# Graph convolution with nearest-node selection and routed expert feed-forward layer

A Trainium2 kernel in raw Bass, and a series of changes to it. Each change is traced through the code, then its result is given.

The kernel is written per engine, and semaphore counts order the engines. For the aggregation, the scalar engine stages edge indices into `idx_ring`, the Pool engine gathers four tiles per group from `z_table` into eight `gath` slots, and the vector engine builds one-hot selections in four `sel` slots. The tensor engine's `group` multiplies each group's gathered rows by its selection into one of four `agg_bank` entries, and the vector engine's `add_group` adds the result into `agg`. A repair path, taken when `n_bad` is above zero, reprocesses groups window by window. A convolution, a normalisation, a gate and the expert layers follow, and several buffers share bytes of one `arena` at different times.

## The inputs

The reference program's inputs, by name, type and shape:

~~~text
x: float32 [12500, 256]
src: int32 [200000]
dst: int32 [200000]
L0_gnn_r: float32 [1, 256]
L0_gnn_W: float32 [256, 256]
L0_gnn_y: int32 [1]
L0_ffn_gate_w: float32 [256, 8]
L0_ffn_gate_b: float32 [8]
L0_ffn_w1: float32 [8, 256, 1024]
L0_ffn_b1: float32 [8, 1024]
L0_ffn_w2: float32 [8, 1024, 256]
L0_ffn_b2: float32 [8, 256]
~~~

## The kernel

This version passes the check below. Parts that the changes do not touch are left out, as marked.

~~~python
import concourse.bass as bass
from concourse import mybir
from contextlib import ExitStack
F32, I32, BF16 = mybir.dt.float32, mybir.dt.int32, mybir.dt.bfloat16
ALU = mybir.AluOpType
ACT = mybir.ActivationFunctionType
AX = mybir.AxisListType
P = 128
def build(nc, x, src, dst, gnn_r, gnn_w, yidx, gate_w, gate_b, w1, b1, w2, b2, out):
    N, D = x.shape
    E = src.shape[0]
    KD = D // P
    NW = -(-N // P)
    LAST = N - (NW - 1) * P
    EPS = 1e-5
    TOPK = 7
    SELF_W = 2.0
    GT = 4
    TILES = -(-E // (P * 16)) * 16
    GROUPS = TILES // GT
    EB = -(-TILES // P)
    FULL = E // P
    FB = FULL // P
    PAD_DST = 16384
    FAR = 1048576.0
    TOP_BASE = float((NW - 1) * P)
    HSTEPS = TILES // 16
    GS = 8
    SR = 4
    IR = 4
    SPIN = 10
    STEPS = TILES // 16
    PAIRS = NW // 2
    ZC = 14
    NZC = NW // ZC
    U = ZC // 2
    NU = NW // U
    DVE_WIN = (NZC - 1) * U
    DVE_NORM = [i for i in range(ZC) if i % 3 == 1]
    ACT_NORM = [i for i in range(ZC) if i % 3 != 1]
    ACT_WIN = NW - DVE_WIN
    NE = gate_w.shape[1]
    F = w1.shape[2]
    FT = F // P
    CAP = max(1, -(-N * 5 // (4 * NE)))
    SLOTS = NE * CAP
    XW = 2 * D + 2
    TOK, GATE = 2 * D, 2 * D + 1
    CR = 2 * P
    NCH = -(-CAP // CR)
    CHUNKS = [(c, min(CR, CAP - c)) for c in range(0, CAP, CR)]
    PC = 2 * NCH
    XSLOTS = 4
    FB2 = FT // 2
    assert PC % XSLOTS == 0 and NCH % 2 == 0 and FB2 == 4 and KD == 2
    ARENA = 20096
    ctx = ExitStack()
    with ctx:
        def sb(name, shape, dt=F32):
            return ctx.enter_context(nc.sbuf_tensor(name, shape, dt))
        def sem(name):
            return ctx.enter_context(nc.semaphore(name))
        def dram(name, shape, dt=F32):
            return nc.dram_tensor(name, shape, dt, kind="Internal").ap()
        bank = [ctx.enter_context(nc.psum_tensor(f"bank{i}", [P, 512], F32)) for i in range(8)]
        up_bank = [bank[2], bank[3], bank[6], bank[7]]
        def turn_bank(j):
            return j if j < 6 else 2
# ... lines 69 to 97 left out
        def carve(shape, dt=F32):
            size = 1
            for n in shape:
                size *= n
            words = size if dt != BF16 else size // 2
            flat = arena[:, at[0]:at[0] + words]
            at[0] += words
            assert at[0] <= ARENA, (at[0], ARENA)
            if dt != F32:
                flat = flat.bitcast(dt)
            if len(shape) == 1:
                return flat
            names = "abcd"[:len(shape)]
            return flat.rearrange(f"p ({' '.join(names)}) -> p {' '.join(names)}", **dict(zip(names[1:], shape[1:])))
# ... lines 112 to 121 left out
        at[0] = GS * GT * D
        src_idx = carve([EB * P], I32)
        dst_f = carve([EB * P])
        lo_b = carve([EB * P], BF16)
        hi_b = carve([EB * P], BF16)
        rel_b = carve([EB * P], BF16)
        here = at[0]
        oh_lo = carve([2, 16, P], BF16)
        oh_hi = carve([2, 16, NW], BF16)
        at[0] = here
        stage_f2 = carve([EB, P])
        at[0] = here
        near_row = carve([8 * P])[0:1, :]
        at[0] = here
        cross_row = carve([TILES])[0:1, :]
        at[0] = here
        sel = carve([SR, GT, P])
        at[0] = here + (2 * 16 * (P + NW)) // 2
        idx_ring = carve([IR, 16], I32)
        bn1 = carve([NW, 6])
        last_i = carve([EB], I32)
        last_low = carve([EB], I32)
        last_lo = carve([16], BF16)
        last_hi = carve([16], BF16)
        first_ring = carve([2, U], I32)
        at[0] = 0
        first_rows = carve([2, U, P])
        is_less = carve([U, P])
        diff = carve([2, U, KD, P])
        at[0] = here + GT * P * 2
        z_stat = carve([U, KD, P])
        z_back = carve([2, D])
        at[0] = here + (2 * 16 * (P + NW)) // 2
        at[0] += IR * 16
        grp_far = carve([GROUPS])
        at[0] = 0
        w1_sb = carve([2, KD, F])
        w2_sb = carve([2, FT, D])
        b2_rows = carve([NE, D])
        gnnw_sb = carve([KD, D])
        gatew_sb = carve([KD, NE])
        b1_cols = carve([NE * FT])
        turn = at[0]
        x_tile = carve([U, D])
        agg_stat = carve([U, KD, P])
        at[0] = turn
        h_tile = carve([U, KD, P])
        h_feat = carve([U, KD, P])
        bn = carve([NW, 6])
        gate_l = carve([NW, NE])
        gate_e = carve([NW, NE])
        gate_t = carve([NW, NE])
        pick = carve([NW, NE])
        b1_rows = carve([P])
        at[0] = turn
        h_send = carve([ZC, XW])
        send_idx = carve([2, ZC // 2], I32)
        at[0] = turn
        xs_rows = carve([XSLOTS, 2, XW])
        xs_feat = carve([2, KD, CR])
# ... lines 182 to 200 left out
        EDGE_TURNS = [(i, b, min(4, EB - b)) for i in range(2) for b in range(0, EB, 4)]
# ... lines 202 to 246 left out
        S = {}
# ... lines 248 to 267 left out
        def _(sp):
# ... lines 269 to 272 left out
            for i, e in enumerate((dst, src)):
# ... lines 274 to 276 left out
                sp.dma_start(stage_i[rows:rows + 1, i, FB, 0:E - FULL * P],
                             e[FULL * P:E].rearrange("(r e) -> r e", r=1)).then_inc(S["edges_in"], 16)
            sp.dma_start(y_i[:, :], yidx.rearrange("(a b) -> a b", a=1).to_broadcast([P, 1])).then_inc(S["y_in"], 16)
            sp.dma_start(r_rows[:, :], gnn_r.to_broadcast([P, D])).then_inc(S["r_in"], 16)
            def load_nodes(c):
                a, b = c * ZC, min((c + 1) * ZC, NW - 1)
                for k in range(KD):
                    sp.dma_start(nodes[:, k, a:b, :], x_win[:, k, a:b, :]).then_inc(x_chunk[c], 16)
# ... lines 285 to 295 left out
            def load_weights(e, j, small=False):
                sp.dma_start(w1_sb[:, j, :, :], w1[bass.ds(e, 1), :, :].rearrange("o (k p) f -> p (o k) f", p=P)).then_inc(S[f"w_in{j}"], 16)
                sp.dma_start(w2_sb[:, j, :, :], w2[bass.ds(e, 1), :, :].rearrange("o (t p) d -> p (o t) d", p=P)).then_inc(S[f"w_in{j}"], 16)
# ... lines 299 to 307 left out
            sp.dma_start(gatew_sb, gate_w.rearrange("(k p) e -> p k e", p=P)).then_inc(S["w_small"], 16)
            sp.dma_start(gateb_sb[:, :], gate_b.rearrange("(o e) -> o e", o=1).to_broadcast([P, NE])).then_inc(S["w_small"], 16)
            sp.dma_start(b1_rows[0:NE * FT, :], b1.rearrange("e (t c) -> (e t) c", c=P)).then_inc(S["w_small"], 16)
            sp.dma_start(b2_rows, b2.rearrange("(o e) d -> o e d", o=1).to_broadcast([P, NE, D])).then_inc(S["w_small"], 16)
            def load_x(w, j):
                sp.dma_start(x_tile[:, j, :], x[bass.ds(w * P, P), :]).then_inc(S[f"xt_in{j}"], 16)
# ... lines 314 to 333 left out
            def load_chunk(e, c, slot):
                c0, n = CHUNKS[c]
                full = n // P
                sp.dma_start(xs_rows[:, slot, 0:full, :],
                             xs[bass.ds(e * CAP + c0, full * P), :].rearrange("(t p) d -> p t d", p=P)).then_inc(S[f"xs_in{slot}"], 16)
                if n % P:
                    sp.dma_start(xs_rows[0:n % P, slot, full:full + 1, :],
                                 xs[bass.ds(e * CAP + (c0 + full * P), n % P), :].rearrange("(t p) d -> p t d", t=1)).then_inc(S[f"xs_in{slot}"], 16)
                else:
                    sp.sem_inc(S[f"xs_in{slot}"], 16)
            def load_or_skip(e, c, slot, took):
                with sp.If(took > CHUNKS[c][0]):
                    load_chunk(e, c, slot)
                with sp.Else():
                    sp.sem_inc(S[f"xs_in{slot}"], 32)
# ... lines 349 to 374 left out
        def _(pool):
            nc.gpsimd.memset(stage_i[:, 0, FB, :], PAD_DST).then_inc(S["edges_cleared"], 1)
            nc.gpsimd.memset(stage_i[:, 1, FB:EB, :], 0).then_inc(S["edges_cleared"], 1)
            pool.wait_ge(S["edges_cleared"], 2)
            nc.gpsimd.memset(nodes[64:P, :, NW - 1, :], 0.0).then_inc(S["edges_cleared"], 1)
            pool.wait_ge(S["edges_cleared"], 3)
            nc.gpsimd.iota(iota_i[:, :], [[1, P]], base=0, channel_multiplier=0).then_inc(S["pool_ch"], 1)
            nc.gpsimd.iota(node_i[:, :], [[P, NW]], base=0, channel_multiplier=1).then_inc(S["pool_ch"], 1)
            nc.gpsimd.iota(win_i[:, :], [[P, NW]], base=0, channel_multiplier=0).then_inc(S["pool_ch"], 1)
            nc.gpsimd.memset(zeros[:, :], 0.0).then_inc(S["pool_ch"], 1)
            nc.gpsimd.memset(ones[:, :], 1.0).then_inc(S["pool_ch"], 1)
            nc.gpsimd.memset(neg_half[:, :], -0.5).then_inc(S["pool_ch"], 1)
            pool.wait_ge(S["pool_ch"], 6)
            pool.sem_inc(S["zeroed"], 1)
            nc.gpsimd.tensor_copy(iota_b[:, :], iota_i[:, :]).then_inc(S["consts"], 1)
            nc.gpsimd.tensor_copy(node_id[:, :], node_i[:, :]).then_inc(S["consts"], 1)
            nc.gpsimd.tensor_copy(win_f[:, :], win_i[:, :]).then_inc(S["consts"], 1)
            for m, shifted in ((ident, 0), (down_one, -1), (corner, P - 1)):
                nc.gpsimd.affine_select(out=m[:, :], in_=zeros[:, 0:P], compare_op=ALU.not_equal, fill=1.0,
# ... lines 394 to 397 left out
            pool.wait_ge(S["dst_rows_out"], 16)
            def fetch_first(q, half, first):
                if not first:
                    pool.wait_ge(S["first_used"], q * 2 + (half - 1))
                    pool.sem_inc(S["tick"], 1)
                nc.gpsimd.tensor_copy(first_ring[:, half, :], first_i[:, bass.ds(q * ZC + half * U, U)]).then_inc(S["first_idx"], 1)
                pool.wait_ge(S["first_idx"], q * 2 + (half + 1))
                pool.sem_inc(S["tick"], 1)
                for i in range(U):
                    nc.gpsimd.indirect_dma_start(
                        first_rows[:, half, i, :], None, dst_rows,
                        bass.IndirectOffsetOnAxis(ap=first_ring[:, half, i:i + 1], axis=0)).then_inc(S[f"first_in{half}"], 16)
            fetch_first(0, 0, True)
            fetch_first(0, 1, True)
            with pool.Fori(1, NZC // 2 + 1) as q:
                fetch_first(q, 0, False)
                fetch_first(q, 1, False)
            pool.wait_ge(S["ssum"], 1)
            nc.gpsimd.tensor_tensor(rstd[:, :], var2[:, :], neg_half[:, :], ALU.pow).then_inc(S["pool_ch"], 1)
            pool.wait_ge(S["pool_ch"], 7)
            nc.gpsimd.tensor_tensor(rstd[:, :], rstd[:, :], not_y[:, :], ALU.mult).then_inc(S["pool_ch"], 1)
            pool.wait_ge(S["pool_ch"], 8)
            nc.gpsimd.tensor_tensor(shift[:, :], rstd[:, :], neg_mean[:, :], ALU.mult).then_inc(S["shift_ok"], 1)
            with pool.Fori(NZC // 2 + 1, NZC) as q:
                fetch_first(q, 0, False)
                fetch_first(q, 1, False)
            pool.wait_ge(S["deg_ok"], 1)
            nc.gpsimd.tensor_tensor(dinv[:, :], deg[:, :], neg_half[:, :], ALU.pow).then_inc(S["deg_ok"], 1)
            for c in range(NZC):
                pool.wait_ge(table_out[c], 16 * KD)
            pool.wait_ge(S["dist_ok"], 2 * NZC)
            def gather_body(q, first):
                for half in range(4):
                    pool.wait_ge(S["idx_ok"], q * 4 + (half + 1))
                    pool.sem_inc(S["tick"], 1)
                    for s in range(4):
                        g, slot = half * 4 + s, (half * 4 + s) % GS
                        if not first or g >= GS:
                            pool.wait_ge(S["agg_ps"], q * 16 + (g - GS + 1))
                            pool.sem_inc(S["tick"], 1)
                        for t in range(GT):
                            nc.gpsimd.indirect_dma_start(
                                gath[:, slot, t, :], None, z_table,
                                bass.IndirectOffsetOnAxis(ap=idx_ring[:, half, s * GT + t:s * GT + t + 1], axis=0),
                            ).then_inc(gathered[slot], 16)
            gather_body(0, True)
            with pool.Fori(1, STEPS // 4) as q:
                gather_body(q, False)
            for half in range(STEPS % 4):
                q = STEPS // 4
                pool.wait_ge(S["idx_ok"], q * 4 + (half + 1))
                for s in range(4):
                    g, slot = half * 4 + s, (half * 4 + s) % GS
                    pool.wait_ge(S["agg_ps"], q * 16 + (g - GS + 1))
                    for t in range(GT):
                        nc.gpsimd.indirect_dma_start(
                            gath[:, slot, t, :], None, z_table,
                            bass.IndirectOffsetOnAxis(ap=idx_ring[:, half, s * GT + t:s * GT + t + 1], axis=0),
                        ).then_inc(gathered[slot], 16)
            pool.wait_ge(S["bases"], 1)
            n_bad = pool.value_load(bad_i[0:1, 0:1], min_val=0, max_val=GROUPS)
            with pool.If(n_bad > 0):
                pool.wait_ge(S["agg_ps"], GROUPS)
                with pool.Fori(0, GROUPS) as g:
                    pool.wait_ge(S["rep_free"], g + 1)
                    pool.sem_inc(S["tick"], 1)
                    nc.gpsimd.tensor_copy(idx_ring[:, 0, 0:GT], src_idx[:, bass.ds(g * GT, GT)]).then_inc(S["rep_idx"], 1)
                    pool.wait_ge(S["rep_idx"], g + 1)
                    pool.sem_inc(S["tick"], 1)
                    for t in range(GT):
                        nc.gpsimd.indirect_dma_start(
                            gath[:, 0, t, :], None, z_table,
                            bass.IndirectOffsetOnAxis(ap=idx_ring[:, 0, t:t + 1], axis=0)).then_inc(S["rep_got"], 16)
            pool.wait_ge(S["var_ok"], 1)
            nc.gpsimd.tensor_tensor(rstd2[:, :], var2[:, :], neg_half[:, :], ALU.pow).then_inc(S["var_ok"], 1)
            pool.wait_ge(S["routed"], 1)
            pool.wait_ge(S["rows_zero"], 16 * (SLOTS // P + 1))
            last_row = pool.to_reg(SLOTS - 1)
            HZ = ZC // 2
            def index_half(to, frm, q, half, s_idx):
                nc.gpsimd.tensor_copy(to[:, half, :], frm[:, bass.ds(q * ZC + half * HZ, HZ)]).then_inc(S[s_idx], 1)
                pool.wait_ge(S[s_idx], q * 2 + half + 1)
                pool.sem_inc(S["tick"], 1)
            def send(q, first):
                for half in range(2):
                    if not first:
# ... lines 484 to 516 left out
        def _(act):
            def node_row(w):
                return nodes[:, :, w, :]
# ... lines 520 to 527 left out
            for b in range(2 * NZC):
                act.wait_ge(S["diff_ok"], KD * (b + 1))
                nc.scalar.activation(diff[:, b % 2, :, :, :], diff[:, b % 2, :, :, :], ACT.Square).then_inc(S["square_ok"], 1)
            def z_tile(w, j):
                nc.scalar.activation(z_stat[:, j, :, :], node_row(w), ACT.Copy).then_inc(S["zstat_ok"], 1)
            act.wait_ge(S["z_ok"], 1)
            for i in range(ZC):
                if i >= U:
                    act.wait_ge(S["zT_ps"], i - U + 1)
                z_tile(i, i % U)
            with act.Fori(1, NZC) as q:
                act.wait_ge(S["z_ok"], q + 1)
                act.sem_inc(S["tick"], 1)
                for i in range(ZC):
                    act.wait_ge(S["zT_ps"], q * ZC + (i - U + 1))
                    z_tile(q * ZC + i, i % U)
            act.wait_ge(S["zeroed"], 1)
            ROW_WIN = SLOTS // P
            act.wait_ge(S["dist_ok"], 2 * NZC)
            def stage_indices(s, ring):
                nc.scalar.activation(idx_ring[:, ring, :], src_idx[:, bass.ds(s * 16, 16)], ACT.Copy).then_inc(S["idx_ok"], 1)
            def zero_rows(i):
                act.dma_start(xs[bass.ds(i * P, P), :], zeros[:, :]).then_inc(S["rows_zero"], 16)
            for s in range(IR):
                stage_indices(s, s)
            EARLY = ROW_WIN - 4 * (STEPS // 4 - 1)
            for i in range(EARLY):
                zero_rows(i)
            with act.Fori(1, STEPS // 4) as q:
                for ring in range(IR):
                    act.wait_ge(S["agg_ps"], q * 16 + (4 * ring - 12))
                    act.sem_inc(S["tick"], 1)
                    stage_indices(q * 4 + ring, ring)
                    zero_rows(q * 4 + (ring + EARLY - 4))
            for ring in range(STEPS % 4):
                act.wait_ge(S["agg_ps"], STEPS // 4 * 16 + (4 * ring - 12))
                stage_indices(STEPS // 4 * 4 + ring, ring)
            act.dma_start(xs[ROW_WIN * P:SLOTS, :], zeros[0:SLOTS - ROW_WIN * P, :]).then_inc(S["rows_zero"], 16)
            act.wait_ge(S["fixed"], 1)
            def agg_tile(w, j):
                nc.scalar.activation(agg_stat[:, j, :, :], node_row(w), ACT.Copy).then_inc(S["aggst_ok"], 1)
            for j in range(U):
                agg_tile(j, j)
            with act.Fori(1, NU) as q:
                for j in range(U):
                    act.wait_ge(S["conv_ps"], q * U + (j - U + 1))
                    agg_tile(q * U + j, j)
            act.wait_ge(S["lnb_ok"], 1)
            def norm_tile(to, w, sm):
                nc.scalar.activation(to, node_row(w), ACT.Identity, bias=shift2[:, bass.ds(w, 1)],
                                     scale=rstd2[:, bass.ds(w, 1)]).then_inc(S[sm], 1)
            for i in ACT_NORM:
                if i >= U:
                    act.wait_ge(S["hT_ps"], i - U + 1)
                    act.sem_inc(S["tick"], 1)
                norm_tile(h_tile[:, i % U, :, :], i, "h_ok")
            with act.Fori(1, NZC) as q:
                for i in ACT_NORM:
                    act.wait_ge(S["hT_ps"], q * ZC + (i - U + 1))
                    act.sem_inc(S["tick"], 1)
                    norm_tile(h_tile[:, i % U, :, :], q * ZC + i, "h_ok")
            act.wait_ge(S["gate_in"], 1)
            nc.scalar.activation(gate_e, gate_l, ACT.Exp).then_inc(S["gate_out"], 1)
            act.wait_ge(S["routed"], 1)
            def send_tile(w, s):
                norm_tile(h_send[:, s, 0:D].rearrange("p (k c) -> p k c", k=KD), w, "send_h")
# ... lines 594 to 604 left out
            with act.Fori(0, NE // 2) as q:
                took = [act.value_load(taken_i[0:1, bass.ds(q * 2 + i, 1)], min_val=0, max_val=N) for i in range(2)]
                act.wait_ge(S["hid_ok"], q * (PC * FT) + FT)
                nc.scalar.activation(b1_pair, b1_cols[:, bass.ds(q * (2 * FT), 2 * FT)], ACT.Copy).then_inc(S["b1_now"], 1)
                act.wait_ge(S["b1_now"], q + 1)
                act.sem_inc(S["tick"], 1)
# ... lines 611 to 623 left out
        def _(dve):
            ch = [0]
            def then(ins):
                ch[0] += 1
                ins.then_inc(S["dve_ch"], 1)
                dve.wait_ge(S["dve_ch"], ch[0])
# ... lines 630 to 674 left out
            nc.vector.tensor_tensor(oh_lo[:, 0, 0:EB, :], iota_b[:, :].unsqueeze(1).to_broadcast([P, EB, P]),
                                    last_lo[:, 0:EB].unsqueeze(2).to_broadcast([P, EB, P]), ALU.is_equal).then_inc(S["last_built"], 1)
            nc.vector.tensor_tensor(oh_hi[:, 0, 0:EB, :], iota_b[:, 0:NW].unsqueeze(1).to_broadcast([P, EB, NW]),
                                    last_hi[:, 0:EB].unsqueeze(2).to_broadcast([P, EB, NW]), ALU.is_equal).then_inc(S["last_built"], 1)
            dve.wait_ge(S["starts_ps"], 1)
            then(nc.vector.tensor_copy(last_hist[:, :], bank[5][:, 0:NW]))
# ... lines 681 to 700 left out
            def count_first(q, half):
                w = q * ZC + half * U
                dve.wait_ge(S[f"first_in{half}"], q * (16 * U) + 16 * U)
                nc.vector.tensor_tensor(is_less, first_rows[:, half, :, :],
                                        node_id[:, bass.ds(w, U)].unsqueeze(2).to_broadcast([P, U, P]), ALU.is_lt).then_inc(S["less_ok"], 1)
                dve.wait_ge(S["less_ok"], q * 2 + (half + 1))
                nc.vector.tensor_reduce(n_less[:, bass.ds(w, U)], is_less, AX.X, ALU.add).then_inc(S["first_used"], 1)
                dve.wait_ge(S["first_used"], q * 2 + (half + 1))
# ... lines 709 to 742 left out
            def one_hots(s, j):
                t0 = s * 16
                nc.vector.tensor_tensor(oh_lo[:, j, :, :], iota_b[:, :].unsqueeze(1).to_broadcast([P, 16, P]),
                                        lo_b[:, bass.ds(t0, 16)].unsqueeze(2).to_broadcast([P, 16, P]),
                                        ALU.is_equal).then_inc(S["hist_built"], 1)
                nc.vector.tensor_tensor(oh_hi[:, j, :, :], iota_b[:, 0:NW].unsqueeze(1).to_broadcast([P, 16, NW]),
                                        hi_b[:, bass.ds(t0, 16)].unsqueeze(2).to_broadcast([P, 16, NW]),
                                        ALU.is_equal).then_inc(S["hist_built"], 1)
# ... lines 751 to 776 left out
            for k in range(KD):
                nc.vector.tensor_tensor(nodes[:, k, bass.ds(wy, 1), :], nodes[:, k, bass.ds(wy, 1), :],
                                        r_y[:, k * P:(k + 1) * P].unsqueeze(1), ALU.add).then_inc(S["mem_patched"], 1)
            dve.wait_ge(S["mem_patched"], KD)
            def differ(b):
                if b >= 2:
                    dve.wait_ge(S["dist_ok"], b - 1)
                for k in range(KD):
                    nc.vector.tensor_tensor(diff[:, b % 2, :, k, :], nodes[:, k, b * U:(b + 1) * U, :],
                                            r_rows[:, k * P:(k + 1) * P].unsqueeze(1).to_broadcast([P, U, P]),
                                            ALU.subtract).then_inc(S["diff_ok"], 1)
                if b >= 1:
                    sum_squares(b - 1)
            def sum_squares(b):
                dve.wait_ge(S["square_ok"], b + 1)
                nc.vector.tensor_reduce(dist[:, b * U:(b + 1) * U], diff[:, b % 2, :, :, :], AX.XY, ALU.add).then_inc(S["dist_ok"], 1)
            AHEAD = 3
            for b in range(2 * AHEAD):
# ... lines 795 to 816 left out
            then(nc.vector.tensor_copy(col_fix[:, :], agg[:, :, bass.ds(ycol, 1)].rearrange("p k o -> p (k o)")))
            dve.wait_ge(S["dist_ok"], 2 * NZC)
            then(nc.vector.scalar_tensor_tensor(near[:, :], dist[:, :], -1.0, not_y[:, :], ALU.mult, ALU.mult))
            then(nc.vector.tensor_tensor(near[:, :], near[:, :], invalid[:, :], ALU.add))
# ... lines 821 to 835 left out
            then(nc.vector.tensor_scalar(room[:, :], bank[2][:, 1:2], -1.0, float(TOPK), ALU.mult, ALU.add))
            then(nc.vector.tensor_tensor_scan(tie_scan[:, :], ones[:, 0:NW], bank[3][:, NW:2 * NW], 0.0, ALU.mult, ALU.add))
            then(nc.vector.tensor_tensor(tie_rank[:, :], tie_scan[:, :], bank[3][:, NW:2 * NW], ALU.subtract))
            then(nc.vector.tensor_tensor(tie_rank[:, :], tie_rank[:, :], bank[3][:, 0:NW], ALU.add))
            then(nc.vector.tensor_scalar(tie_rank[:, :], tie_rank[:, :], room[:, 0:1], None, ALU.is_le))
            then(nc.vector.tensor_tensor(chosen[:, :], tied[:, :], tie_rank[:, :], ALU.mult))
            then(nc.vector.tensor_tensor(chosen[:, :], chosen[:, :], above[:, :], ALU.add))
            dve.sem_inc(S["chosen_ok"], 1)
            def select(g, j):
                nc.vector.tensor_tensor(sel[:, j, :, :], iota_b[:, :].unsqueeze(1).to_broadcast([P, GT, P]),
                                        rel_b[:, bass.ds(g * GT, GT)].unsqueeze(2).to_broadcast([P, GT, P]),
                                        ALU.is_equal).then_inc(S["sel_ok"], 1)
            def add_group(g, j, first):
                base = dve.value_load(base_i[0:1, bass.ds(g, 1)], min_val=0, max_val=(NW - 1) * P)
                if not first:
                    dve.wait_ge(S["agg_added"], g)
                dve.wait_ge(S["agg_ps"], g + 1)
                where = agg[:, :, bass.ds(base, P)]
                nc.vector.tensor_tensor(where, where, agg_bank[j][:, 0:D].rearrange("p (k c) -> p k c", k=KD),
                                        ALU.add).then_inc(S["agg_added"], 1)
            for j in range(SR):
                select(j, j)
            add_group(0, 0, True)
            select(SR, 0)
            for j in range(1, SR):
                add_group(j, j, False)
                select(SR + j, j)
            with dve.Fori(1, GROUPS // SR - 1) as q:
                for j in range(SR):
                    add_group(q * SR + j, j, False)
                    select(q * SR + (j + SR), j)
            for j in range(SR):
                add_group(GROUPS - SR + j, j, False)
            dve.wait_ge(S["agg_added"], GROUPS)
            n_bad = dve.value_load(bad_i[0:1, 0:1], min_val=0, max_val=GROUPS)
            with dve.If(n_bad > 0):
                dve.sem_inc(S["rep_bad"], 1)
                dve.wait_ge(S["rep_dst"], 1)
                nc.vector.tensor_scalar(grp_far, bank[4][:, 0:GROUPS], -FAR, FAR, ALU.mult, ALU.add).then_inc(S["rep_bad"], 1)
                dve.wait_ge(S["rep_bad"], 2)
                by_group = dst_f[:, 0:TILES].rearrange("p (g t) -> p g t", t=GT)
                nc.vector.tensor_tensor(by_group, by_group, grp_far.unsqueeze(2).to_broadcast([P, GROUPS, GT]),
                                        ALU.add).then_inc(S["rep_bad"], 1)
                dve.wait_ge(S["rep_bad"], 3)
                with dve.Fori(0, GROUPS) as g:
                    with dve.Fori(0, NW) as w:
                        nc.vector.tensor_scalar(rep_rel[:, :], dst_f[:, bass.ds(g * GT, GT)], win_f[:, bass.ds(w, 1)], None,
                                                ALU.subtract).then_inc(S["rep_relok"], 1)
                        dve.wait_ge(S["rep_relok"], g * NW + (w + 1))
                        nc.vector.tensor_tensor(sel[:, 0, :, :], iota_b[:, :].unsqueeze(1).to_broadcast([P, GT, P]),
                                                rep_rel[:, :].unsqueeze(2).to_broadcast([P, GT, P]),
                                                ALU.is_equal).then_inc(S["rep_sel"], 1)
                        where = agg[:, :, bass.ds(w * P, P)]
                        dve.wait_ge(S["rep_ps"], g * NW + (w + 1))
                        nc.vector.tensor_tensor(where, where, bank[0][:, 0:D].rearrange("p (k c) -> p k c", k=KD),
                                                ALU.add).then_inc(S["rep_added"], 1)
                        dve.wait_ge(S["rep_added"], g * NW + (w + 1))
# ... lines 893 to 899 left out
            def residual(q, j):
                w = q * U + j
                dve.wait_ge(S["conv_ps"], w + 1)
                dve.wait_ge(S[f"xt_in{j}"], q * 16 + 16)
                nc.vector.scalar_tensor_tensor(nodes[:, :, w, :], bank[j][:, 0:D].rearrange("p (k c) -> p k c", k=KD),
                                               dinv[:, bass.ds(w, 1)], x_tile[:, j, :].rearrange("p (k c) -> p k c", k=KD),
                                               ALU.mult, ALU.add).then_inc(S["x1_ok"], 1)
            def stats(q, j):
                dve.wait_ge(S["x1_ok"], q * U + j + 1)
                dve.sem_inc(S["tick"], 1)
                nc.vector.bn_stats(bn[:, bass.ds(q * U + j, 1), :].rearrange("p o s -> p (o s)"),
                                   nodes[:, :, q * U + j, :]).then_inc(S["bn_ok"], 1)
# ... lines 912 to 926 left out
            dve.sem_inc(S["lnb_ok"], 1)
            def feat(w, j, first):
                dve.wait_ge(S["hT_ps"], w + 1)
                if not first:
                    dve.wait_ge(S["logit_ps"], w - U + 1)
                nc.vector.tensor_copy(h_feat[:, j, :, :], bank[turn_bank(j)][:, 0:D].rearrange("p (k c) -> p k c", k=KD)).then_inc(S["hT_ok"], 1)
            def take_logits(step, half):
                dve.wait_ge(S["logit_ps"], step * U + U)
                nc.vector.tensor_copy(gate_l[:, bass.ds(step * U, U), :],
                                      bank[6 + half][:, 0:U * NE].rearrange("p (w e) -> p w e", e=NE)).then_inc(S["gate_taken"], 1)
            def norm_ahead(q, i):
                if i % ZC in DVE_NORM:
                    w = q * ZC + i
                    nc.vector.tensor_scalar(h_tile[:, i % U, :, :], nodes[:, :, w, :], rstd2[:, bass.ds(w, 1)],
                                            shift2[:, bass.ds(w, 1)], ALU.mult, ALU.add).then_inc(S["h_dve"], 1)
            def gate_windows(q, first, last):
                for half in range(2):
                    for j in range(U):
                        feat(q * ZC + (half * U + j), j, first and half == 0)
                        if not (last and half == 1):
                            norm_ahead(q, half * U + j + U)
                    if not (first and half == 0):
                        take_logits(q * 2 + (half - 1), 1 - half)
# ... lines 950 to 957 left out
            def over(ap):
                return ap.unsqueeze(2).to_broadcast([P, NW, NE])
            def per_expert(ap):
                return ap.unsqueeze(1).to_broadcast([P, NW, NE])
# ... lines 962 to 980 left out
            HW = NW // 2
# ... lines 982 to 1004 left out
            dve.sem_inc(S["routed"], 1)
            def send_parts(q, first):
                for half in range(2):
                    if not first:
# ... lines 1009 to 1020 left out
            def feats(q, s, took):
                n = CHUNKS[s % NCH][1]
                with dve.If(took > CHUNKS[s % NCH][0]):
                    dve.wait_ge(S["xT_ps"], q * PC + (s + 2))
                    dve.wait_ge(S["l1_ps"], q * (PC * FB2) + (s + 1) * FB2)
                    nc.vector.tensor_copy(xs_feat[:, s % 2, :, 0:n],
                                          bank[s % 2].rearrange("p (k c) -> p k c", k=KD)[:, :, 0:n]).then_inc(S["xT_ok"], 1)
                with dve.Else():
                    dve.wait_ge(S["xT_ok"], q * PC + (s + 2))
                    dve.sem_inc(S["xT_ok"], 1)
            BIG = 3.4028234e38
            STEPS_ROW = 10
            def slot_free(q, s, slot):
                if s < 2:
                    dve.wait_ge(S["pair_sent"], q + 1)
                else:
                    dve.wait_ge(S[f"out_done{slot}"], q * (16 * NCH) + 16 * (s // 2))
# ... lines 1038 to 1044 left out
                        def step(ins):
                            at_step[0] += 1
                            ins.then_inc(S["row_step"], 1)
                        def done():
                            dve.wait_ge(S["row_step"], q * (2 * PC * STEPS_ROW) + ((2 * s + t) * STEPS_ROW + at_step[0]))
# ... lines 1050 to 1094 left out
        def _(pe):
# ... lines 1096 to 1112 left out
            nc.tensor.matmul(bank[4][:, 0:GROUPS], ones[0:1, :], grp_cmp[0:1, :], start=True, stop=True)
            nc.tensor.matmul(bank[4][0:1, GROUPS:GROUPS + 1], disorder[:, :], ones[:, 0:1], start=True, stop=True).then_inc(S["cmp_ps"], 1)
            pe.wait_ge(S["last_built"], 2)
            for b in range(EB):
# ... lines 1117 to 1134 left out
            def start_window(w, j):
                for k in range(KD):
                    last = nc.tensor.transpose(bank[j][:, k * P:(k + 1) * P], z_stat[:, j, k, :], ident[:, :])
                last.then_inc(S["zT_ps"], 1)
# ... lines 1139 to 1149 left out
                                        start=True, stop=True)
            last.then_inc(S["near_ps"], 1)
            pe.wait_ge(S["near_ok"], 2)
            nc.tensor.matmul(bank[2][:, 0:1], ones[0:1, :], top8[0:1, TOPK - 1:TOPK], start=True, stop=True).then_inc(S["near_ps"], 1)
            pe.wait_ge(S["near_ok"], 3)
            nc.tensor.matmul(bank[2][:, 1:2], ones[:, :], n_above[:, :], start=True, stop=True)
            nc.tensor.matmul(bank[3][:, 0:NW], tri[:, :], tied[:, :], start=True, stop=True)
            nc.tensor.matmul(bank[3][:, NW:2 * NW], ones[:, :], tied[:, :], start=True, stop=True).then_inc(S["near_ps"], 1)
            pe.wait_ge(S["chosen_ok"], 1)
            nc.tensor.matmul(bank[3][:, 0:KD], zeros[:, 0:P], zeros[:, 0:KD], start=True, stop=False)
            def chosen_rows(q):
                for j in range(2):
                    pe.wait_ge(S[f"zb_in{j}"], q * 16 + 16)
                    for k in range(KD):
                        last = nc.tensor.matmul(bank[3][:, k:k + 1], z_back[:, j, k * P:(k + 1) * P], chosen[:, bass.ds(q * 2 + j, 1)],
                                                start=False, stop=False)
                    last.then_inc(S["zb_used"], 1)
            def group(g, q, slot, first):
                j = slot % SR
                pe.wait_ge(S["sel_ok"], g + 1)
                pe.wait_ge(gathered[slot], q * 64 + 64)
                if not first:
                    pe.wait_ge(S["agg_added"], g - (SR - 1))
                for k in range(KD):
                    for t in range(GT):
                        last = nc.tensor.matmul(agg_bank[j][:, k * P:(k + 1) * P], gath[:, slot, t, k * P:(k + 1) * P],
                                                sel[:, j, t, :], start=(t == 0), stop=(t == GT - 1))
                last.then_inc(S["agg_ps"], 1)
                for _ in range(SPIN):
                    nc.tensor.matmul(bank[5][:, :], iota_b[:, :], iota_b[:, :].unsqueeze(1).to_broadcast([P, 4, P]),
                                     start=True, stop=True)
            for slot in range(GS):
                group(slot, 0, slot, slot < SR)
            chosen_rows(0)
            with pe.Fori(1, GROUPS // GS) as q:
                for slot in range(GS):
                    group(q * GS + slot, q, slot, False)
                chosen_rows(q)
            nc.tensor.matmul(bank[3][:, 0:KD], zeros[:, 0:P], zeros[:, 0:KD], start=False, stop=True).then_inc(S["selps"], 1)
            n_bad = pe.value_load(bad_i[0:1, 0:1], min_val=0, max_val=GROUPS)
            with pe.If(n_bad > 0):
                pe.wait_ge(S["rep_bad"], 1)
                nc.tensor.matmul(bank[4][:, 0:GROUPS], ones[0:1, :], grp_bad[0:1, :], start=True, stop=True).then_inc(S["rep_dst"], 1)
                pe.sem_inc(S["rep_free"], 1)
                with pe.Fori(0, GROUPS) as g:
                    pe.wait_ge(S["rep_got"], g * (16 * GT) + 16 * GT)
                    pe.sem_inc(S["tick"], 1)
                    with pe.Fori(0, NW) as w:
                        pe.wait_ge(S["rep_sel"], g * NW + (w + 1))
# ... lines 1199 to 1207 left out
            pe.wait_ge(S["b1_ok"], 1)
            def convolve(w, j, first):
                pe.wait_ge(S["aggst_ok"], w + 1)
                if not first:
                    pe.wait_ge(S["x1_ok"], w - U + 1)
                for k in range(KD):
                    last = nc.tensor.matmul(bank[j][:, 0:D], agg_stat[:, j, k, :], gnnw_sb[:, k, :], start=(k == 0), stop=(k == KD - 1))
                last.then_inc(S["conv_ps"], 1)
            for j in range(U):
                convolve(j, j, True)
            with pe.Fori(1, NU) as q:
                for j in range(U):
                    convolve(q * U + j, j, False)
            def turn_rows(q, i, first):
                w, j = q * ZC + i, i % U
                by, mine = ("h_dve", DVE_NORM) if i % ZC in DVE_NORM else ("h_ok", ACT_NORM)
# ... lines 1224 to 1231 left out
                last.then_inc(S["hT_ps"], 1)
            def logits(q, half, j, first):
                pe.wait_ge(S["hT_ok"], q * ZC + (half * U + j + 1))
                if j == 0 and not first:
                    pe.wait_ge(S["gate_taken"], q * 2 + (half - 1))
                for k in range(KD):
                    last = nc.tensor.matmul(bank[6 + half][:, j * NE:(j + 1) * NE], h_feat[:, j, k, :], gatew_sb[:, k, :],
                                            start=(k == 0), stop=(k == KD - 1))
                last.then_inc(S["logit_ps"], 1)
            def gate_step(q, half, first, last):
                for j in range(U):
                    logits(q, half, j, first)
                    if not last:
                        turn_rows(q, half * U + U + j, False)
# ... lines 1246 to 1255 left out
            HW = NW // 2
# ... lines 1257 to 1261 left out
            def turn_chunk(q, s):
                n = CHUNKS[s % NCH][1]
                pe.wait_ge(S[f"xs_in{s % XSLOTS}"], q * (32 * PC // XSLOTS) + (32 * (s // XSLOTS) + 32))
                pe.wait_ge(S["xT_ok"], q * PC + (s + 1))
                for k in range(KD):
                    for t in range(-(-n // P)):
                        m = min(P, n - t * P)
                        last = nc.tensor.transpose(bank[s % 2][:, k * CR + t * P:k * CR + t * P + m],
                                                   xs_rows[0:m, s % XSLOTS, t, k * P:(k + 1) * P], ident[0:m, 0:m])
                last.then_inc(S["xT_ps"], 1)
            def skip_turn(q, s):
                pe.wait_ge(S["xT_ps"], q * PC + (s + 1))
                pe.sem_inc(S["xT_ps"], 1)
# ... lines 1275 to 1287 left out
            def down(q, s):
                j, n = s // NCH, CHUNKS[s % NCH][1]
                for t in range(2):
                    m = min(P, n - t * P)
                    pe.wait_ge(S["y_ok"], q * (2 * PC) + (2 * s + t + 1))
                    for f in range(FT):
                        if t == 0 and f % 2 == 0:
                            pe.wait_ge(S["hid_ok"], q * (PC * FT) + ((s + 1) * FT + f + 2))
                        last = nc.tensor.matmul(bank[4 + t][0:m, 0:D], hid[:, f, t * P:t * P + m], w2_sb[:, j, f, :],
                                                start=(f == 0), stop=(f == FT - 1))
                    last.then_inc(S["l2_ps"], 1)
# ... lines 1299 to 1302 left out
            def turn_or_skip(q, s, took):
                with pe.If(took > CHUNKS[s % NCH][0]):
                    turn_chunk(q, s)
                with pe.Else():
                    skip_turn(q, s)
# ... lines 1308 to 1325 left out
_INS = ["x", "src", "dst", "L0_gnn_r", "L0_gnn_W", "L0_gnn_y", "L0_ffn_gate_w", "L0_ffn_gate_b",
        "L0_ffn_w1", "L0_ffn_b1", "L0_ffn_w2", "L0_ffn_b2"]
def kernel(**inputs):
# ... lines 1329 to 1333 left out
    for name in _INS:
        v = np.ascontiguousarray(inputs[name])
        arrays[f"in_{name}"] = v
        args.append(nc.dram_tensor(f"in_{name}", v.shape, mybir.dt.from_np(v.dtype), kind="ExternalInput").ap())
    out = nc.dram_tensor("out", arrays["in_x"].shape, F32, kind="ExternalOutput").ap()
# ... lines 1339 to 1342 left out
~~~

## The check

Each version is built for the chip and then run in the instruction-level simulator with its race detector on. The run must end, and the outputs must be finite and agree with the reference within bounds. A version can fail by a data race (a PSUM bank conflict among them), a semaphore race, a deadlock, NaN or inf, wrong values, a read of memory that it has not written, or a refusal by the build. The simulator fills memory that was never written with NaN and refuses most reads of bytes that still belong to an earlier tile.

## Change 1, to the kernel above

~~~diff
--- before.py
+++ after.py
@@ -28,7 +28,6 @@
     GS = 8
     SR = 4
     IR = 4
-    SPIN = 10
     STEPS = TILES // 16
     PAIRS = NW // 2
     ZC = 14
@@ -1175,9 +1174,6 @@
                         last = nc.tensor.matmul(agg_bank[j][:, k * P:(k + 1) * P], gath[:, slot, t, k * P:(k + 1) * P],
                                                 sel[:, j, t, :], start=(t == 0), stop=(t == GT - 1))
                 last.then_inc(S["agg_ps"], 1)
-                for _ in range(SPIN):
-                    nc.tensor.matmul(bank[5][:, :], iota_b[:, :], iota_b[:, :].unsqueeze(1).to_broadcast([P, 4, P]),
-                                     start=True, stop=True)
             for slot in range(GS):
                 group(slot, 0, slot, slot < SR)
             chosen_rows(0)
~~~

The change deletes SPIN and the filler matmuls that group issued into bank[5] after each group's agg_ps increment. Two things are to be checked: whether no later instruction depends on what those matmuls left in bank[5] or on the name SPIN, and whether the waits on sel_ok, gathered and agg_added order group's accesses without the time the filler took.

The deleted matmuls wrote `bank[5][:, :]` with `start=True, stop=True` and raised no semaphore. Before them, `last_hist` is copied from that bank after `starts_ps`. After them, `convolve` opens `bank[j][:, 0:D]` with `start=(k == 0)` and `residual` reads those columns after `conv_ps`, `feat` reads `bank[turn_bank(j)]` after `hT_ps`, and `down` opens `bank[4 + t]` with `start=(f == 0)`. These uses overwrite before they read. The diff removes the definition of SPIN together with the loop that names it.

`select` raises `sel_ok` once per group, and `group` waits for g + 1. A slot visit has GT = 4 gathers of 16, which is the 64 in `pe.wait_ge(gathered[slot], q * 64 + 64)`. From g = 4 on, `agg_added` at g - 3 means that add_group(g - 4), the last reader of the same bank, is done.

In the other direction, `select` reuses a slot behind `add_group`, which waits for `agg_ps` at g + 1. That increment sits on the last of eight matmuls, and the Trainium skill's TensorE page states that matmuls complete in program order. Pool refills a `gath` slot only after `agg_ps` has counted the group that read it. Counts, not elapsed time, order these accesses.

Verdict: it passes the check.

Result: the version passed the check.

## Change 2, on top of change 1

~~~diff
--- before.py
+++ after.py
@@ -850,21 +850,17 @@
                     dve.wait_ge(S["agg_added"], g)
                 dve.wait_ge(S["agg_ps"], g + 1)
                 where = agg[:, :, bass.ds(base, P)]
-                nc.vector.tensor_tensor(where, where, agg_bank[j][:, 0:D].rearrange("p (k c) -> p k c", k=KD),
+                nc.vector.tensor_tensor(where, where, bank[j][:, 0:D].rearrange("p (k c) -> p k c", k=KD),
                                         ALU.add).then_inc(S["agg_added"], 1)
-            for j in range(SR):
-                select(j, j)
+            select(0, 0)
+            select(1, 1)
             add_group(0, 0, True)
-            select(SR, 0)
-            for j in range(1, SR):
-                add_group(j, j, False)
-                select(SR + j, j)
-            with dve.Fori(1, GROUPS // SR - 1) as q:
-                for j in range(SR):
-                    add_group(q * SR + j, j, False)
-                    select(q * SR + (j + SR), j)
-            for j in range(SR):
-                add_group(GROUPS - SR + j, j, False)
+            with dve.Fori(0, (GROUPS - 2) // 2) as q:
+                for j in range(2):
+                    dve.wait_ge(S["agg_ps"], q * 2 + j + 1)
+                    select(q * 2 + (j + 2), j)
+                    add_group(q * 2 + (j + 1), (j + 1) % 2, False)
+            add_group(GROUPS - 1, 1, False)
             dve.wait_ge(S["agg_added"], GROUPS)
             n_bad = dve.value_load(bad_i[0:1, 0:1], min_val=0, max_val=GROUPS)
             with dve.If(n_bad > 0):
~~~

The change rewrites the vector engine's aggregation loop to alternate two sel slots and to add from bank[j], where it used SR slots and agg_bank[j]. Two things are to be checked: whether the sel slot and bank that group uses for each g match those of select and add_group, and whether each select waits until the matmuls that read its slot's earlier contents have finished.

The tensor engine keeps `j = slot % SR` with SR = 4, so group 2 reads `sel[:, 2, t, :]` and group 3 reads slot 3. The rewritten calls pass only 0 and 1: `select(q * 2 + (j + 2), j)` puts group 2's selection into slot 0 and group 3's into slot 1. A sel slot has GT * P = 512 words, so slots 2 and 3 start 1024 words past `here`. That is where `z_stat` is carved, with 7 * 2 * 128 = 1792 words that `z_tile` has written. Groups with g % 4 of 2 or 3 multiply their gathered rows by those leftovers. The memory is written, but it is no selection, so no matmul forms their sums. `add_group` also reads only `bank[0]` and `bank[1]`, while `group` spreads over four `agg_bank` entries, so at most two of the four entries are ever added.

The slot order itself holds. `dve.wait_ge(S["agg_ps"], q * 2 + j + 1)` lets a slot be rewritten only after group q * 2 + j. The calls make GROUPS selections and GROUPS additions, so all waits are met. The loop ends with the sums of at least half the groups missing from `agg` and wrong ones added in their place.

Verdict: it gives wrong values.

Result: the version gave wrong values.

~~~text
output 0 (12500, 256): relative error 2.595e-01 (under 2e-2 is asked for); farthest at (5867, 109): -3.263679265975952 for 0.9781632423400879
~~~

## Change 3, to the kernel above

~~~diff
--- before.py
+++ after.py
@@ -426,14 +426,22 @@
             for c in range(NZC):
                 pool.wait_ge(table_out[c], 16 * KD)
             pool.wait_ge(S["dist_ok"], 2 * NZC)
+            STEPS = TILES // 32
+            def take_indices(t0, half):
+                nc.gpsimd.tensor_copy(idx_ring[:, half, :], src_idx[:, bass.ds(t0, 16)]).then_inc(S["idx_ok"], 1)
             def gather_body(q, first):
-                for half in range(4):
-                    pool.wait_ge(S["idx_ok"], q * 4 + (half + 1))
+                for half in range(2):
+                    if not first:
+                        for s in range(4):
+                            pool.wait_ge(gathered[half * 4 + s], q * 64)
+                        pool.sem_inc(S["tick"], 1)
+                    take_indices(q * 32 + half * 16, half)
+                    pool.wait_ge(S["idx_ok"], q * 2 + half + 1)
                     pool.sem_inc(S["tick"], 1)
                     for s in range(4):
-                        g, slot = half * 4 + s, (half * 4 + s) % GS
-                        if not first or g >= GS:
-                            pool.wait_ge(S["agg_ps"], q * 16 + (g - GS + 1))
+                        slot = half * 4 + s
+                        if not first:
+                            pool.wait_ge(S["agg_ps"], (q - 1) * 8 + slot + 1)
                             pool.sem_inc(S["tick"], 1)
                         for t in range(GT):
                             nc.gpsimd.indirect_dma_start(
~~~

The change has the Pool engine copy indices into two rows of idx_ring itself, with STEPS redefined there as TILES // 32 and gather_body covering two halves. Two things are to be checked: whether gather_body's loop and the unchanged tail together gather all GROUPS groups, and whether idx_ring and idx_ok have no other writer unordered with take_indices, stage_indices included.

With STEPS = TILES // 32 inside the Pool function, `gather_body` runs STEPS // 4 times at 8 groups each, and the tail adds 4 * (STEPS % 4). GROUPS is TILES // 4, at least 8 * STEPS, so most groups are never gathered and the tensor engine would starve on `gathered`. That shortage bites only after the groups that are gathered, so an earlier fault counts first.

The scalar engine still runs `stage_indices(s, s)` for four rows right after `act.wait_ge(S["dist_ok"], 2 * NZC)`. Pool passes the same `dist_ok` count, writes row 0 in `take_indices(0, 0)`, and issues gathers that read `idx_ring[:, 0, 0:1]` and raise `gathered[0]`. Before it writes row 0, the scalar engine waits on no count that `take_indices` or those gathers raise. Its write can fall while a gather still reads the row.

Both engines also raise `idx_ok`, so `pool.wait_ge(S["idx_ok"], q * 2 + half + 1)` does not identify whose copy is complete. At q = 1 the contents differ too: Pool puts tiles from 32 into row 0, the scalar engine tiles from 64. The accesses to `idx_ring` are unordered.

Verdict: it fails with a data race.

Result: the version failed with a data race.

~~~text
RaceCondition: Single-core race (core 0)
WRITE(arena) without proper synchronization with prior op READ(arena) that updates gathered0 to 16, but this WRITE only waited on gathered0 >= 0.
Prior Instruction I-1122 :  PL DMACopy out=[dt.float32@arena_set:[[20096, 128], [1, 256]]] in=[dt.float32@z_table_set:[[256, 12544], [1, 256]], dt.int32@arena_set+17632:[[20096, 128], [1, 1]], R[Pool_last_index_1120]] queue=qPoolDynamic mode=Copy oob_is_err=True cce_op=AluOpType.bypass single_packet=False ant_dge_precooked=False  update:S[gathered0]+=16
Current Instruction I-2160 : ACT Activation wait:S[dist_ok]>=14 out=[dt.int32@arena_set+17632:[[20096, 128], [1, 16]]] in=[dt.int32@arena_set+8192:[[20096, 128], [1, 16]], 0, 1, 0] func=ActivationFunctionType.Copy  update:S[idx_ok]++1
~~~
